# A change to a kernel

A Trainium2 kernel in Tile. Each change is traced through the code before it is run; then its result is given, and at the end why.

## The inputs

From the reference program:

~~~python
kernel_name = 'mk_adaln_ffn_d2_seqx_r4_59dd1c'
~~~

The reference program's inputs, by name, type and shape:

~~~text
x: float32 [8, 256, 512]
itok_Bx257_0_4111: int32 [8, 257]
itok_B_37_3939: int32 [8]
itok_B_0_6: int32 [8]
L0_cond_Wq: float32 [512, 512]
L0_cond_Wk: float32 [256, 512]
L0_cond_Wv: float32 [256, 512]
L0_cond_Wo: float32 [512, 512]
L0_cond_q_norm_scale: float32 [64]
L0_cond_k_norm_scale: float32 [64]
L0_cond_k_blocks: float32 [4112, 4, 16, 64]
L0_cond_v_blocks: float32 [4112, 4, 16, 64]
L0_ffn_gate_w: float32 [8, 512]
L0_ffn_W: float32 [512, 512]
L0_ffn_atoms: float32 [64, 4096]
L0_ffn_expert_atom_weights: float32 [8, 64]
L0_ffn_importance: float32 [8, 4096]
L0_ffn_mask_idx: int32 [4096]
L1_cond_W: float32 [512, 512]
L1_cond_A: float32 [8, 16, 512]
L1_cond_Bm: float32 [8, 512, 16]
L1_cond_scalings: float32 [8]
L1_ffn_gate_w: float32 [512, 8]
L1_ffn_fc1_w: float32 [8, 512, 512]
L1_ffn_fc1_b: float32 [8, 512]
L1_ffn_fc2_w: float32 [8, 512, 512]
L1_ffn_fc2_b: float32 [8, 512]
L1_ffn_alpha: float32 [8]
~~~

## The kernel

This version passes the check below. Parts that the changes do not touch are left out, as marked.

~~~python
from contextlib import ExitStack
import concourse.bass as bass
import concourse.tile as tile
from concourse import mybir
from concourse.masks import make_identity
from concourse._compat import with_exitstack
F32 = mybir.dt.float32
I32 = mybir.dt.int32
F32R = mybir.dt.float32r
BF16 = mybir.dt.bfloat16
AF = mybir.ActivationFunctionType
ALU = mybir.AluOpType
AX = mybir.AxisListType
PSUM = bass.MemoryType.PSUM
DRAM = bass.MemoryType.DRAM
P = 128
B, T, D = 8, 256, 512
N = B * T
NT = N // P
NTB = N // 512
KC = D // P
H, G, HD = 8, 4, 64
HALF = HD // 2
BLOCK, NBLK, NPOOL, WIN = 16, 257, 16 * 257, 256
NCAND = WIN // BLOCK + 1
SCALE = 256.0**-0.5
EPS = 1e-6
E = 8
NS = 4096
NSC = NS // P
ATOMS = 64
NTILE = 39
SKIP = float(1 << 20)
NEG = -1e30
HUGE = 2.0**100
# ... lines 36 to 43 left out
def two_layer_kernel(ctx: ExitStack, tc: tile.TileContext, io: dict, out: list):
    nc = tc.nc
    ctx.enter_context(nc.allow_non_contiguous_dma(reason="small index, scale and bias loads"))
    const = ctx.enter_context(tc.tile_pool(name="const", bufs=1))
    dram = ctx.enter_context(tc.tile_pool(name="dram", bufs=1, space=DRAM))
    kv_new = dram.tile([N, 3 * G * HD], F32, name="kv_new")
    delta_d = dram.tile([D * D + P, E], F32, name="delta_d")
    h_d = dram.tile([N, D], F32, name="h_d")
    g_d = dram.tile([N, D], F32, name="g_d")
    y_d = dram.tile([NTILE * P, D], F32, name="y_d")
    ident = const.tile([P, P], F32, name="ident")
# ... lines 55 to 57 left out
    def constants(tmp):
# ... lines 59 to 89 left out
        for name, sign in (("below", 1), ("above", -1)):
            tri = tmp.tile([P, P], F32, name="tri", tag="tri", bufs=2)
            nc.gpsimd.memset(tri, 1.0)
            nc.gpsimd.affine_select(
# ... lines 94 to 96 left out
                fill=0.0,
# ... lines 98 to 128 left out
    def hot_tile():
        return big.tile([P, 2 * NT, P + 3 * NTILE], BF16, name="hot", tag="big")
    def dispatch(oh, ps, tag, fill=lambda n: None, hot=None, meanwhile=lambda: None):
# ... lines 132 to 147 left out
        for k in range(4):
            src, dst = scan[k % 2], scan[1 - k % 2]
            lo = pad - (1 << k)
# ... lines 151 to 164 left out
        for k in range(3):
            src, dst = ends[k % 2], ends[1 - k % 2]
            lo = 4 - (1 << k)
# ... lines 168 to 172 left out
        slot = route.tile([P, NT, E], F32, name="slot")
        nc.vector.tensor_tensor(
            slot, earlier, base[:, None, :].to_broadcast([P, NT, E]), ALU.add
        )
        own = route.tile([P, 2, NT, E], F32, name="own", tag="own")
        nc.vector.tensor_tensor(
            own, oh, slot[:, None, :, :].to_broadcast([P, 2, NT, E]), ALU.mult
        )
        pos = route.tile([P, 2 * NT], F32, name="pos")
# ... lines 182 to 184 left out
        first = route.tile([P, 2 * NT], F32, name="first")
        nc.vector.tensor_scalar(
            first, pos, P / 2 - 0.5, MAGIC * P, ALU.subtract, ALU.add
        )
        nc.vector.tensor_scalar(first, first, MAGIC * P, None, ALU.subtract)
        first_b = route.tile([P, 2 * NT], BF16, name="first_b")
        nc.vector.tensor_copy(first_b, first)
        q = route.tile([P, 2 * NT], BF16, name="q")
        nc.vector.tensor_tensor(q, pos, first, ALU.subtract)
        fill(3)
# ... lines 195 to 198 left out
        pv = ps.tile([P, 2, NTILE], F32, name="pv", tag=tag)
        CUT = 4
        step = 2 * NT // CUT
        for k in range(CUT):
            ks = slice(k * step, (k + 1) * step)
# ... lines 204 to 210 left out
            nc.vector.tensor_tensor(
# ... lines 212 to 214 left out
                ALU.mult,
            )
            nc.scalar.activation(
                val[:, ks, 1, :], ohj[:, ks, :], AF.Copy, scale=C["row"]
# ... lines 219 to 226 left out
        for k in range(2 * NT):
            if k == NT:
                fill(1)
# ... lines 230 to 236 left out
        tok = route.tile([P, 2, NTILE], F32, name="tok")
        nc.vector.tensor_copy(tok, pv)
        tokf = route.tile([P, NTILE], F32, name="tokf")
        nc.vector.scalar_tensor_tensor(
            tokf, tok[:, 0, :], float(P), tok[:, 1, :], ALU.mult, ALU.add
        )
        src_i = keep.tile([P, NTILE], I32, name="src_i")
        nc.vector.tensor_scalar(src_i, tokf, -float(P), 0.0, ALU.add, ALU.max)
        r["src"] = src_i
        done = route.tile([P, NTILE, E], F32, name="done", tag="own")
        full = [P, NTILE, E]
        nc.vector.tensor_tensor(
            done,
            end[:, None, :].to_broadcast(full),
            C["start"][:, :, None].to_broadcast(full),
            ALU.is_le,
        )
        ef = route.tile([P, NTILE], F32, name="ef")
        nc.vector.tensor_reduce(ef, done, AX.X, ALU.add)
        e_i = keep.tile([P, NTILE], I32, name="e_i")
        nc.vector.tensor_scalar(e_i, ef, float(E - 1), None, ALU.min)
# ... lines 258 to 263 stand in the diff
        (lo_eng or nc.vector).tensor_tensor(lo, src, hi, ALU.subtract)
    def passes(ps, left, right, start=True, stop=True):
        for n, (a, b) in enumerate(((0, 0), (0, 1), (1, 0))):
            last = nc.tensor.matmul(
                ps, left[a], right[b], start=(start and n == 0), stop=(stop and n == 2)
            )
        return last
    def half_tile(pool, tag="big", name="half"):
        return pool.tile([P, 2, KC, D], F32R, name=name, tag=tag)
    def gate_weights(wg, raw, gate_name, pool, ps, tag):
        gw = pool.tile([P, KC, E], F32, name="gw")
        nc.sync.dma_start(gw, io[gate_name].rearrange("(c p) e -> p c e", p=P))
        nc.gpsimd.memset(wg.bitcast(F32), 0.0)
        pw = ps.tile([P, KC, E], F32, name="pw", tag=tag)
        for m in range(KC):
# ... lines 279 to 286 left out
        split((wg[:, :, :E], wg[:, :, E : 2 * E]), pw)
        return gw
    def logits(lg, pg, tb, sb, ps, tag, sbtag):
        g = sb.tile([2 * E, 512], F32, name="g", tag=sbtag)
        nc.vector.tensor_copy(g, pg[: 2 * E, :])
        sum_logits(lg, g, tb, ps, tag)
    def sum_logits(lg, g, tb, ps, tag):
        pl = ps.tile([P, 4, 2 * E], F32, name="pl", tag=tag)
        for t in range(4):
            nc.tensor.transpose(
                pl[:, t, :], g[:, t * P : (t + 1) * P], ident[: 2 * E, : 2 * E]
            )
        nc.vector.tensor_reduce(
            lg[:, 4 * tb : 4 * tb + 4, :],
            pl.rearrange("p t (v e) -> p t e v", v=2),
            AX.X,
            ALU.add,
        )
    big = ctx.enter_context(tc.tile_pool(name="big", bufs=8))
    keep = ctx.enter_context(tc.tile_pool(name="keep", bufs=2))
    with tc.tile_pool(name="tmp", bufs=1) as tmp:
        C = constants(tmp)
    with ExitStack() as att:
        ap = att.enter_context(tc.tile_pool(name="ap", bufs=1))
        wg0 = ap.tile([P, KC, P], F32R, name="wg0")
        NCK = 2 * WIN // P
        NW = 2 * WIN // BLOCK + 1
        NCB = B * NCAND
        kv_i = ap.tile([P, B], I32, name="kv_i")
        nc.sync.dma_start(kv_i, io["kv_lens"].partition_broadcast(P))
        kvf = ap.tile([P, B], F32, name="kvf")
        nc.vector.tensor_copy(kvf, kv_i)
        slot_i = ap.tile([P, B], I32, name="slot_i")
        nc.vector.tensor_scalar(slot_i, kv_i, 4, None, ALU.arith_shift_right)
        nc.vector.tensor_scalar(slot_i, slot_i, NBLK, None, ALU.min)
        xsrc = io["xT"].rearrange("(c p) n -> p c n", p=P)
        QTs = []
        prep = {}
        with ExitStack() as proj:
            dp = proj.enter_context(tc.tile_pool(name="dp", bufs=1))
            dw = proj.enter_context(tc.tile_pool(name="dw", bufs=2))
            xp = proj.enter_context(tc.tile_pool(name="xp", bufs=2))
            idxp = proj.enter_context(tc.tile_pool(name="idxp", bufs=1))
            wp = proj.enter_context(tc.tile_pool(name="wp", bufs=1))
            qp = proj.enter_context(tc.tile_pool(name="qp", bufs=2))
            psd = proj.enter_context(tc.tile_pool(name="psd", bufs=1, space=PSUM))
            pst = proj.enter_context(tc.tile_pool(name="pst", bufs=2, space=PSUM))
            psq = proj.enter_context(tc.tile_pool(name="psq", bufs=2, space=PSUM))
            def load_x(tb):
                x2 = big.tile([P, 2, KC, 512], F32R, name="x2", tag="big")
                for k in range(KC):
                    raw = xp.tile([P, 512], F32, name="xraw", bufs=3)
                    nc.sync.dma_start(raw, xsrc[:, k, tb * 512 : (tb + 1) * 512])
                    split(
# ... lines 341 to 345 left out
            wq = [big.tile([P, KC, 1024], F32R, name=f"wq{a}", tag="big") for a in range(2)]
            wsrc = io["wqkvT"].rearrange("(c p) o -> p c o", p=P)
            x2 = big.tile([P, 2, KC, 512], F32R, name="x2", tag="big")
            stage = [big.tile([P, 8, 512], F32, name="stage", tag="big") for _ in range(2)]
# ... lines 350 to 399 left out
            tab_i = idxp.tile([P, B, NW], I32, name="tab_i")
            for b in range(B):
                v = nc.sync.value_load(slot_i[0:1, b : b + 1], min_val=0, max_val=NBLK)
                nc.sync.dma_start(
                    tab_i[:, b, :],
                    io["table"][b : b + 1, bass.ds(v, NW)]
# ... lines 406 to 410 left out
            part_i = idxp.tile([P, B], I32, name="part_i")
            nc.gpsimd.iota(part_i, pattern=[[0, B]], base=0, channel_multiplier=1)
            low_i = idxp.tile([P, B], I32, name="low_i")
            nc.vector.tensor_scalar(low_i, kv_i, BLOCK - 1, None, ALU.bitwise_and)
# ... lines 415 to 417 left out
            d_i = idxp.tile([P, B], I32, name="d_i")
# ... lines 419 to 421 left out
            nc.vector.tensor_scalar(part_i, part_i, BLOCK - 1, None, ALU.bitwise_and)
            off = idxp.tile([P, B], F32, name="off")
            nc.vector.tensor_copy(off, part_i)
            ND = P // BLOCK + 1
            nd_i = idxp.tile([P, ND], I32, name="nd_i")
# ... lines 427 to 437 left out
            mine = idxp.tile([P, B, NCK, ND], F32, name="mine")
            for c in range(NCK):
                c0 = c * P // BLOCK
                nc.vector.tensor_tensor(
                    mine[:, :, c, :], dth, tab[:, :, c0 : c0 + ND], ALU.mult
                )
            krow = ap.tile([P, B, NCK], F32, name="krow")
            nc.vector.tensor_reduce(krow, mine, AX.X, ALU.add)
            nc.vector.scalar_tensor_tensor(
                krow,
                krow,
                float(BLOCK),
                off[:, :, None].to_broadcast([P, B, NCK]),
                ALU.mult,
                ALU.add,
            )
            j_i = idxp.tile([P, B, NCAND], I32, name="j_i")
            nc.gpsimd.iota(
                j_i, pattern=[[T, B], [BLOCK, NCAND]], base=0, channel_multiplier=0
            )
            cand16 = idxp.tile([P, B, NCAND], F32, name="cand16")
            nc.vector.tensor_scalar(
                cand16, tab[:, :, WIN // BLOCK :], float(BLOCK), None, ALU.mult
# ... lines 461 to 465 left out
            nc.vector.tensor_scalar(clast, cand16, float(BLOCK - 1), None, ALU.add)
            nc.vector.scalar_tensor_tensor(
                clast[:, :, NCAND - 1], low, -1.0, cand16[:, :, NCAND - 1], ALU.add, ALU.add
            )
            FAR = float(1 << 17)
            shift = ap.tile([P, B, NCAND], F32, name="shift")
            nc.vector.tensor_copy(shift, j_i)
            nc.vector.scalar_tensor_tensor(
                shift, shift, FAR, cand16, ALU.add, ALU.subtract
            )
            nc.vector.tensor_tensor(
                shift, shift, low[:, :, None].to_broadcast([P, B, NCAND]), ALU.subtract
            )
            cfirst_r = cfirst.rearrange("p b j -> p (b j)")
            clast_r = clast.rearrange("p b j -> p (b j)")
            shift_r = shift.rearrange("p b j -> p (b j)")
# ... lines 482 to 490 stand in the diff
                    )
# ... lines 492 to 497 stand in the diff
                nc.vector.tensor_scalar(
                    has[:, 0, :], w, 0.5, SKIP, ALU.is_gt, ALU.mult
                )
                nc.vector.tensor_tensor(
                    has[:, 0, :], has[:, 0, :], krow[:, b, :], ALU.add
                )
                nc.vector.tensor_scalar(
                    idx_old[:, b, :], has[:, 0, :], 0.0, None, ALU.max
                )
                nc.vector.tensor_scalar(
                    has[:, 1, :], w, 0.5, SKIP, ALU.is_lt, ALU.mult
                )
                nc.vector.tensor_tensor(w, w, krow[:, b, :], ALU.add)
                nc.vector.tensor_scalar(w, w, -FAR, 0.0, ALU.add, ALU.max)
                nc.vector.tensor_tensor(idx_new[:, b, :], w, has[:, 1, :], ALU.add)
# ... lines 513 to 517 left out
            def delta_base(i):
                k, half = i // 2, (i % 2) * D // 2
                if i == 0:
                    nc.sync.dma_start(w0, io["w0T"].rearrange("(c p) o -> p c o", p=P))
                if half == 0:
                    w0e.append(big.tile([P, D, E], F32, name="w0e", tag="big"))
                for r in range(half, half + D // 2, P):
                    nc.scalar.copy(
# ... lines 526 to 530 left out
            def delta_mix():
                eaw = dp.tile([E, 2, ATOMS], F32, name="eaw")
                nc.sync.dma_start(eaw[:, 0, :], io["eaw"])
                imp = dp.tile([P, NSC, E], F32, name="imp")
                nc.sync.dma_start(imp, io["impT"].rearrange("(k p) e -> p k e", p=P))
# ... lines 536 to 538 left out
                nc.scalar.activation(
                    eaw[:, 0, :], eaw[:, 0, :], AF.Exp, bias=emx, accum_out=esm
                )
                nc.vector.reciprocal(esm, esm)
                nc.vector.tensor_scalar(eaw[:, 0, :], eaw[:, 0, :], esm, None, ALU.mult)
                nc.vector.tensor_copy(eaw[:, 1, :], eaw[:, 0, :])
                pe = psd.tile([P, E], F32, name="pe", tag="pd")
                nc.tensor.transpose(
                    pe, eaw.rearrange("e a k -> e (a k)"), ident[:E, :E]
                )
                mix = dp.tile([P, 2, E], F32R, name="mix")
                split((mix[:, 0, :], mix[:, 1, :]), pe)
                nc.scalar.activation(imp, imp, AF.Exp, scale=-1.0)
# ... lines 552 to 554 left out
            def delta_weights():
                mix, imp = prep["mix"], prep["imp"]
                pw = psd.tile([P, NSC, 2 * E], F32, name="pw", tag="pd")
                raw = big.tile([P, NS], F32, name="atoms_raw", tag="big")
                two = big.tile([P, NS], F32R, name="atoms_two", tag="big")
                for q in range(2):
                    qs = slice(q * NS // 2, (q + 1) * NS // 2)
                    for a in range(2):
                        nc.sync.dma_start(
                            raw[a * ATOMS : (a + 1) * ATOMS, qs], io["atoms"][:, qs]
                        )
                    nc.scalar.copy(two[:, qs], raw[:, qs])
                    nc.gpsimd.tensor_tensor(
                        two[ATOMS:, qs], raw[ATOMS:, qs], two[ATOMS:, qs], ALU.subtract
                    )
                    for k in range(q * NSC // 2, (q + 1) * NSC // 2):
# ... lines 571 to 577 left out
                weighted = dp.tile([P, NSC, E], F32, name="weighted")
# ... lines 579 to 584 left out
                nc.vector.tensor_tensor(weighted, weighted, imp, ALU.mult)
# ... lines 586 to 622 left out
                    same = dw.tile([P, P], BF16, name="same", bufs=3)
# ... lines 624 to 668 left out
            def add_delta(k):
                nc.gpsimd.indirect_dma_start(
                    out=delta_d,
                    out_offset=bass.IndirectOffsetOnAxis(
                        ap=prep["put"][:, k : k + 1], axis=0
                    ),
                    in_=prep["sums"][:, k, :],
                    in_offset=None,
                    bounds_check=D * D + P - 1,
                    compute_op=ALU.add,
                )
            delta_mix()
            NH = H + G
# ... lines 682 to 695 left out
            def project(i, heads, x2):
                h0, h1 = heads
                tb, cols = i // 4, slice((i % 4) * P, (i % 4) * P + P)
# ... lines 699 to 723 left out
                nc.vector.tensor_tensor(
# ... lines 725 to 727 left out
                    ALU.mult,
                )
                gc = gains[tb][:, :, i % 4]
                qb = qp.tile([P, NH, HD], F32, name="qb")
                for n, (lo, hi) in enumerate(((0, H), (H, NH))):
                    if lo < h0 or hi > h1:
                        continue
                    full = [P, hi - lo, HD]
                    nc.gpsimd.tensor_tensor(
                        qb[:, lo:hi, :],
                        qn[:, lo:hi, :],
                        gc[:, 1, n, None, :].to_broadcast(full),
                        ALU.mult,
                    )
                    nc.vector.tensor_tensor(
                        row[:, lo:hi, :],
                        qn[:, lo:hi, :],
                        gc[:, 0, n, None, :].to_broadcast(full),
                        ALU.mult,
                    )
                nc.vector.tensor_tensor(
                    row[:, hs, lo_], row[:, hs, lo_], qb[:, hs, hi_], ALU.subtract
                )
                last = nc.vector.tensor_tensor(
                    row[:, hs, hi_], row[:, hs, hi_], qb[:, hs, lo_], ALU.add
                )
                if h1 == NH:
                    rows_i = kv_new[i * P : (i + 1) * P, :]
                    twice = rows_i[:, : 2 * G * HD].rearrange("p (g v d) -> p g v d", v=2, d=HD)
                    for v in range(2):
                        nc.scalar.dma_start(twice[:, :, v, :], row[:, H:NH, :])
                    nc.scalar.dma_start(
                        rows_i[:, 2 * G * HD :],
                        row[:, NH:, :].rearrange("p h d -> p (h d)"),
                    )
                if h0 > 0:
                    return last
                q2 = qp.tile([P, H, 2, HD], F32R, name="q2")
                split(
# ... lines 767 to 770 left out
                for u in range(2):
# ... lines 772 to 778 left out
                    nc.scalar.copy(QTs[tb][:, 4 * u : 4 * u + 4, cols], pt)
                return last
            with tc.manual_schedule(engines={mybir.EngineType.Pool}):
                for i in range(NT):
                    tb = i // 4
                    if i % 4 == 0:
                        if i > 0:
                            x2 = x_next
                        rotation(tb)
                        QTs.append(big.tile([P, H, 512], F32R, name="QT", tag="big"))
                    last = project(i, (0, NH) if tb < NTB - 1 else (H, NH), x2)
                    with tc.issue_after(last.ins):
                        if i < 2 * KC:
                            delta_base(i)
                        if i == 1:
                            wo_raw = stage[1][:, KC:]
                            nc.sync.dma_start(wo_raw, io["wo"].rearrange("(c p) o -> p c o", p=P))
                            gate_weights(wg0, wo_raw, "gate0T", wp, psd, "pd")
# ... lines 797 to 799 left out
                            delta_places()
                        if i % 4 == 2 and i < NT - 2:
                            x_next = load_x(tb + 1)
                        if 4 <= i < 8:
                            sum_same(i - 4)
                        if i >= 8:
                            add_delta(i - 8)
                        if i == 9 or i == 11:
                            find_rows((i - 9) // 2, idxp, "m")
                for i in range(NT - 4, NT):
                    project(i, (0, H), x2)
        kvp = att.enter_context(tc.tile_pool(name="kvp", bufs=8))
        wop = att.enter_context(tc.tile_pool(name="wop", bufs=1))
        bp = att.enter_context(tc.tile_pool(name="bp", bufs=2))
        sp = att.enter_context(tc.tile_pool(name="sp", bufs=2))
        route = att.enter_context(tc.tile_pool(name="route", bufs=1))
        ps_o = att.enter_context(tc.tile_pool(name="ps_o", bufs=3, space=PSUM))
        ps_p = att.enter_context(tc.tile_pool(name="ps_p", bufs=2, space=PSUM))
        ps_s = att.enter_context(tc.tile_pool(name="ps_s", bufs=3, space=PSUM))
        WU = 3 * P
        band = wop.tile([P, WU], F32, name="band")
        nc.gpsimd.memset(band, 0.0)
        nc.gpsimd.affine_select(
            out=band,
            in_=band,
            compare_op=ALU.is_gt,
            fill=NEG,
            base=0,
            pattern=[[1, WU]],
            channel_multiplier=-1,
        )
        nc.gpsimd.affine_select(
            out=band,
            in_=band,
            compare_op=ALU.is_ge,
            fill=NEG,
            base=WIN,
# ... lines 837 to 1029 stand in the diff
        nc.vector.tensor_scalar(co0[:, 0, :], co0[:, 1, :], 1.0, None, ALU.add)
        nc.vector.reciprocal(co0[:, 0, :], co0[:, 0, :])
# ... lines 1032 to 1038 stand in the diff
    held = cs.enter_context(tc.tile_pool(name="held", bufs=1))
    def transposed(src, dst, cols):
        pt = ps_t.tile([P, KC, P], F32, name="pt", tag="pt")
        for k in range(KC):
            nc.tensor.transpose(pt[:, k, :], src[:, k * P : (k + 1) * P], ident)
        split((dst[:, 0, :, cols], dst[:, 1, :, cols]), pt)
    def load_delta(k):
        raw = big2.tile([P, E, D], F32, name="raw", tag="big")
        hi = big.tile([P, E, D], F32R, name="hi", tag="big")
        lo = big.tile([P, E, D], F32R, name="lo", tag="big")
        flat = raw.rearrange("p e r -> p (e r)")
        nc.sync.dma_start(flat, dsrc[k])
        split((hi, lo), flat.rearrange("p (r e) -> p e r", e=E))
        return hi, lo
    PIECE = 2
    def load_raw(src, k, pool, eng):
        raw = pool.tile([P, E, D], F32R, name="raw", tag="big")
        for e in range(0, E, PIECE):
            last = eng.dma_start(raw[:, e : e + PIECE].bitcast(F32), src[k][:, e : e + PIECE])
        return raw, last
    def split_raw(raw, lo_eng=None):
        hi = big.tile([P, E, D], F32R, name="hi", tag="big")
        for e in range(0, E, PIECE):
            es = slice(e, e + PIECE)
            split((hi[:, es], raw[:, es]), raw[:, es].bitcast(F32), lo_eng)
        return hi, raw
    def slot_tile(r, j):
        t = rows.tile([P, D + 8], F32, name="hs", tag="hs", bufs=4)
# ... lines 1067 to 1081 stand in the diff
            hs, at = slot_tile(r, j)
            fetch(j, hs)
            hT = rows.tile([P, 2, KC, P], F32R, name="slotT", bufs=GROUP)
            transposed(hs, hT, slice(0, P))
            v = nc.tensor.value_load(at, min_val=0, max_val=E - 1)
            py = ps_m.tile([P, D], F32, name="py", tag="pm")
            todo.append((j, hT, v, py, at))
        for k in range(KC):
            for j, hT, v, py, at in todo:
                last = passes(
                    py,
                    (hT[:, 0, k, :], hT[:, 1, k, :]),
                    [part[:, bass.ds(v, 1), :] for part in parts[k]],
                    start=(k == 0),
                    stop=(k == KC - 1),
                )
            if after_chunk:
                after_chunk(k)
        for j, hT, v, py, at in todo:
            finish(j, py, at)
        return last
    def condition_weights():
        c = {}
        raw = big2.tile([P, 2 * KC, D], F32, name="w1_raw", tag="big")
        nc.sync.dma_start(raw[:, :KC], io["w1T"].rearrange("(c p) o -> p c o", p=P))
        nc.sync.dma_start(raw[:, KC:], io["w1"].rearrange("(c p) o -> p c o", p=P))
        w1 = half_tile(big2, name="w1")
        split((w1[:, 0], w1[:, 1]), raw[:, :KC])
        c["w1"] = w1
        c["raw"] = raw[:, KC:]
        for name, src in (("b", "b_rows"), ("a", "aT"), ("bT", "bT")):
            t = held.tile([P, D], F32, name=f"{name}_raw")
            c[name] = t
            if name == "bT":
                nc.sync.dma_start(t, io[src])
            else:
                nc.sync.dma_start(
                    t.rearrange("p (c r) -> p c r", c=KC),
                    io[src].rearrange("(c p) r -> p c r", p=P),
                )
        ad_i = held.tile([P, B], I32, name="ad_i")
        nc.sync.dma_start(ad_i, io["adapter_idx"].partition_broadcast(P))
        adf = held.tile([P, B], F32, name="adf")
        nc.vector.tensor_copy(adf, ad_i)
        own_i = held.tile([P, 1], I32, name="own_i")
# ... lines 1127 to 1131 left out
        nc.sync.dma_start(scal, io["scal_rows"])
        use = held.tile([P, B], F32, name="use")
        nc.vector.tensor_scalar(use, adf, own, scal, ALU.is_equal, ALU.mult)
# ... lines 1135 to 1137 left out
        for n in range(2):
            nc.sync.dma_start(out[n][N:, :], zrow[:, n * D // 2 : (n + 1) * D // 2])
        return c
    dsrc = delta_d[: D * D, :].rearrange("(c p r) e -> c p (r e)", p=P, r=D)
    fc = {n: io[f"{n}_w"].rearrange("e (c p) o -> c p e o", p=P) for n in ("fc1", "fc2")}
# ... lines 1143 to 1145 left out
    with ExitStack() as moe:
        GROUP = 4
        rows = moe.enter_context(tc.tile_pool(name="rows0", bufs=3))
        ps_m = moe.enter_context(tc.tile_pool(name="ps_m0", bufs=6, space=PSUM))
        ps_t = moe.enter_context(tc.tile_pool(name="ps_t0", bufs=2, space=PSUM))
        def fetch_h(j, hs):
            gathered(hs, h_d, r0["src"][:, j : j + 1], N - 1)
        def put_y(j, py, at):
            yrow = rows.tile([P, D], F32, name="yrow")
            nc.any.tensor_copy(yrow, py)
            nc.sync.dma_start(y_d[j * P : (j + 1) * P, :], yrow)
        parts = [load_delta(k) for k in range(KC)]
        for n, js in enumerate(groups(GROUP, 0)):
            if n == 8:
                cond = condition_weights()
            last = expert_products(r0, js, fetch_h, parts, put_y)
        with tc.issue_after(last.ins):
# ... lines 1163 to 1177 left out
    route = cs.enter_context(tc.tile_pool(name="route1", bufs=1))
# ... lines 1179 to 1181 left out
    ps_a = cs.enter_context(tc.tile_pool(name="ps_a1", bufs=3, space=PSUM))
# ... lines 1183 to 1187 left out
    lg1 = route.tile([P, NT, E], F32, name="lg")
    x1Ts, xas = [], []
    xa_all = big.tile([P, NTB, 2, 512], F32R, name="xa_all", tag="big")
    pend = {}
    def fetch(i):
        if i % 4 == 0:
            pend["x1T"] = half_tile(big, name="x1T")
            pend["yas"] = big.tile([P, 8, D], F32, name="yas", tag="big")
# ... lines 1196 to 1202 left out
    def combine(i, xt, yas):
# ... lines 1204 to 1214 left out
        cols = slice((i % 4) * P, (i % 4 + 1) * P)
        hi, lo = (x1Ts[i // 4][:, a, :, cols] for a in range(2))
# ... lines 1217 to 1239 left out
    def gate(tb):
        x1T, xa = x1Ts[tb], xas[tb]
        pg = ps_a.tile([P, 512], F32, name="pg", tag="pa")
# ... lines 1243 to 1253 left out
    def condition(i):
        pc = ps_m.tile([P, D], F32, name="pcond", tag="pm")
        x1T, xa = x1Ts[i // 4], xas[i // 4]
        cols = slice((i % 4) * P, (i % 4 + 1) * P)
# ... lines 1258 to 1270 left out
    engines = {
# ... lines 1272 to 1276 left out
    cs.enter_context(tc.manual_schedule(engines=engines))
    if True:
        got = [fetch(i) for i in range(AHEAD)]
        lo = None
        for i in range(NT + 4):
            if i < NT:
                if i + AHEAD < NT:
                    got.append(fetch(i + AHEAD))
                last, lo = lo, combine(i, *got[i])
# ... lines 1286 to 1289 left out
            tb = i // 4 - 1
# ... lines 1291 to 1307 left out
    def take_weights(k):
        raw, _ = load_raw(fc["fc1"], k, big if k else big2, nc.gpsimd if k < 2 else nc.sync)
        hi = big.tile([P, E, D], F32R, name="hi", tag="big")
# ... lines 1311 to 1316 left out
        for _ in range(min(n, len(pieces))):
            split(*pieces.pop(0))
    def fill(n):
        nonlocal filled
        for i in range(filled, filled + n):
            condition(i)
            split_pieces(1)
        filled += n
# ... lines 1325 to 1388 left out
    with ExitStack() as moe:
# ... lines 1390 to 1394 left out
            return big2.tile([P, E, D], F32, name=name, tag="big")
# ... lines 1396 to 1410 left out
        def fetch_g(j, gs):
            last = gathered(gs, g_d, r1["src"][:, j : j + 1], N - 1)
# ... lines 1413 to 1425 left out
        def add_y(j, py, at):
            yw = biased(py, at, b2)
            nc.scalar.activation(yw, yw, AF.Copy, scale=wslot[:, j : j + 1])
            for c in range(2):
                cs = slice(c * D // 2, (c + 1) * D // 2)
                nc.gpsimd.indirect_dma_start(
                    out=out[c],
                    out_offset=bass.IndirectOffsetOnAxis(ap=dst_i[:, j : j + 1], axis=0),
                    in_=yw[:, cs],
                    in_offset=None,
                    bounds_check=N + P - 1,
# ... lines 1437 to 1441 left out
        def next_weights(k):
            parts2.append(split_raw(raws[k]))
            if k + 1 < KC:
                raw, last = load_raw(fc["fc2"], k + 1, big, nc.sync)
# ... lines 1446 to 1485 left out
):
# ... lines 1487 to 1534 left out
    io = {
# ... lines 1536 to 1546 left out
    return np.concatenate(halves, axis=1).reshape(B, T, D)
~~~

## The check

Each version is built for the chip and then run in the instruction-level simulator with its race detector on. The run must end, and the outputs must be finite and agree with the reference within bounds. A version can fail by a data race, a semaphore race, a deadlock, NaN or inf, wrong values, a read of memory that it has not written, or a refusal by the build. The simulator fills memory that was never written with NaN and refuses most reads of bytes that still belong to an earlier tile. Tile gives a tile its slot at its first write; tiles of one tag take their slots in the order in which the code first writes them, while other ready work may be reordered; a deadlock over slots is found when the kernel is built.

## Change 1, to the kernel above

~~~diff
--- before.py
+++ after.py
@@ -258,6 +258,15 @@
         r["expert"] = e_i
         r.update(pos=pos, tok=tok, tokf=tokf, ohq=ohq, ohj=ohj, val=val, hot=hot)
         return r
+    def gathered(t, table, idx, last):
+        return nc.gpsimd.indirect_dma_start(
+            out=t,
+            out_offset=None,
+            in_=table,
+            in_offset=bass.IndirectOffsetOnAxis(ap=idx, axis=0),
+            bounds_check=last,
+            oob_is_err=False,
+        )
     def split(dst, src, lo_eng=None):
         hi, lo = dst
         nc.scalar.copy(hi, src)
@@ -482,9 +491,12 @@
             win = ap.tile([P, B, NCK], F32, name="win")
             idx_old = ap.tile([P, B, NCK], I32, name="idx_old")
             idx_new = ap.tile([P, B, NCK], I32, name="idx_new")
-            def find_rows(b, pool, tag):
-                m = pool.tile([P, NCK, NCB], F32, name="m", tag=tag)
-                for c in range(NCK):
+            found = {}
+            def find_rows(b, pool, tag, part=None):
+                if part in (None, 0):
+                    found[b] = pool.tile([P, NCK, NCB], F32, name="m", tag=tag, bufs=1)
+                m = found[b]
+                for c in range(NCK) if part is None else range(part, min(part + 1, NCK)):
                     row = krow[:, b, c : c + 1]
                     nc.vector.scalar_tensor_tensor(
                         m[:, c, :], clast_r, row, shift_r, ALU.is_ge, ALU.mult
@@ -492,6 +504,8 @@
                     nc.vector.scalar_tensor_tensor(
                         m[:, c, :], cfirst_r, row, m[:, c, :], ALU.is_le, ALU.mult
                     )
+                if part is not None and part < NCK:
+                    return
                 w = win[:, b, :]
                 nc.vector.tensor_reduce(w, m, AX.X, ALU.max)
                 has = ap.tile([P, 2, NCK], F32, name="has", bufs=2)
@@ -837,193 +851,250 @@
             pattern=[[-1, WU]],
             channel_multiplier=1,
         )
-        key_i = bp.tile([P, 2 * WIN], I32, name="key_i", tag="outside", bufs=1)
+        key_i = sp.tile([P, 2 * WIN], I32, name="key_i", tag="hrow")
         nc.gpsimd.iota(key_i, pattern=[[1, 2 * WIN]], base=-WIN, channel_multiplier=0)
-        keyf = wop.tile([P, 2 * WIN], F32, name="keyf")
-        nc.vector.tensor_copy(keyf, key_i)
+        keyf = wop.tile([P, 2, 2 * WIN], F32, name="keyf")
         edge = wop.tile([P, 2, B], F32, name="edge")
-        nc.vector.tensor_scalar(edge[:, 0, :], kvf, -HUGE, None, ALU.mult)
-        nc.vector.tensor_scalar(
-            edge[:, 1, :], kvf, float(1 - NBLK * BLOCK), HUGE, ALU.add, ALU.mult
-        )
+        for n, (scale, last) in enumerate(((HUGE, 0.0), (-HUGE, float(1 - NBLK * BLOCK)))):
+            nc.vector.tensor_scalar(keyf[:, n, :], key_i, scale, None, ALU.mult)
+            nc.vector.tensor_scalar(edge[:, n, :], kvf, last, scale, ALU.add, ALU.mult)
         woT_raw = big.tile([P, KC, D], F32, name="woT_raw", tag="big")
         nc.sync.dma_start(woT_raw, io["woT"].rearrange("(c p) o -> p c o", p=P))
         woT = half_tile(big, name="woT")
-        split((woT[:, 0], woT[:, 1]), woT_raw)
-        def gather(b):
-            kvs = []
-            for c in range(NCK):
-                kv = kvp.tile([P, 3 * G * HD], F32, name="kv")
-                for table, idx, last in (
-                    (io["cache"], idx_old, NPOOL * BLOCK - 1),
-                    (kv_new, idx_new, N - 1),
-                ):
-                    nc.gpsimd.indirect_dma_start(
-                        out=kv,
-                        out_offset=None,
-                        in_=table,
-                        in_offset=bass.IndirectOffsetOnAxis(
-                            ap=idx[:, b, c : c + 1], axis=0
-                        ),
-                        bounds_check=last,
-                        oob_is_err=False,
+        att.enter_context(
+            tc.manual_schedule(
+                engines={
+                    mybir.EngineType.PE,
+                    mybir.EngineType.DVE,
+                    mybir.EngineType.Activation,
+                    mybir.EngineType.Pool,
+                }
+            )
+        )
+        steps = [(b, t, u) for b in range(B) for t in range(T // P) for u in range(2)]
+        NH4 = 4 * len(steps)
+        LAG = 4
+        kv_of, ks_of, mask_of, e_of, pT_of, po_of = {}, {}, {}, {}, {}, {}
+        oTs = []
+        lg0 = route.tile([P, NT, E], F32, name="lg")
+        def gather(b, chunks, new):
+            for c in chunks:
+                if not new:
+                    kv_of.setdefault(b, []).append(kvp.tile([P, 3 * G * HD], F32, name="kv"))
+                if new:
+                    gathered(kv_of[b][c], kv_new, idx_new[:, b, c : c + 1], N - 1)
+                else:
+                    gathered(
+                        kv_of[b][c], io["cache"], idx_old[:, b, c : c + 1], NPOOL * BLOCK - 1
                     )
-                kvs.append(kv)
-            return kvs
-        def key_stack(kvs):
-            KS = big.tile([P, 2, G, 2 * WIN], F32R, name="KS", tag="big")
-            for c in range(NCK):
-                pk = ps_o.tile([P, G, P], F32, name="pk", tag="ps_o")
-                for g in range(G):
-                    nc.tensor.transpose(pk[:, g, :], kvs[c][:, g * P : (g + 1) * P], ident)
-                split([KS[:, a, :, c * P : (c + 1) * P] for a in range(2)], pk)
-            return KS
+        slot_work = {}
+        now = 0
+        def later(n, f):
+            slot_work.setdefault(now + n, []).append(f)
+        def split_later(dst, src):
+            hi, lo = dst
+            later(1, lambda: nc.scalar.copy(hi, src))
+            later(2, lambda: nc.vector.tensor_tensor(lo, src, hi, ALU.subtract))
+        def key_stack(b, c):
+            if c == 0:
+                ks_of[b] = big.tile([P, 2, G, 2 * WIN], F32R, name="KS", tag="big")
+            pk = ps_o.tile([P, G, P], F32, name="pk", tag="ps_o")
+            for g in range(G):
+                nc.tensor.transpose(pk[:, g, :], kv_of[b][c][:, g * P : (g + 1) * P], ident)
+            split_later([ks_of[b][:, a, :, c * P : (c + 1) * P] for a in range(2)], pk)
         def masks(b):
-            mask = bp.tile([P, T // P, WU], F32, name="mask")
-            for n, s in enumerate((-HUGE, HUGE)):
-                outside = bp.tile([P, 2 * WIN], F32, name="outside", bufs=1)
-                nc.scalar.activation(
-                    outside, keyf, AF.Relu, bias=edge[:, n, b : b + 1], scale=s
-                )
-                for t in range(T // P):
-                    nc.gpsimd.tensor_tensor(
-                        mask[:, t, :],
-                        mask[:, t, :] if n else band,
-                        outside[:, t * P : t * P + WU],
-                        ALU.subtract,
-                    )
-            return mask
-        def scores(b, t, u, KS, mask):
+            mask_of[b] = bp.tile([P, T // P, WU], F32, name="mask")
+            near = bp.tile([P, 2 * WIN], F32, name="near", bufs=1)
+            nc.vector.tensor_scalar(
+                near, keyf[:, 0, :], edge[:, 0, b : b + 1], 0.0, ALU.add, ALU.min
+            )
+            nc.vector.scalar_tensor_tensor(
+                near, keyf[:, 1, :], edge[:, 1, b : b + 1], near, ALU.add, ALU.min
+            )
+            for t in range(T // P):
+                nc.gpsimd.tensor_tensor(
+                    mask_of[b][:, t, :], band, near[:, t * P : t * P + WU], ALU.add
+                )
+        def scores(s):
+            n, h = divmod(s, 4)
+            b, t, u = steps[n]
+            e = e_of[s] = sp.tile([P, WU], F32, name="e", bufs=LAG + 1)
+            mn = sp.tile([P, 1], F32, name="mn", bufs=LAG + 1)
+            sm = sp.tile([P, 1], F32, name="sm", bufs=LAG + 1)
             cols = slice((b % 2) * T + t * P, (b % 2) * T + (t + 1) * P)
-            e = sp.tile([P, 4, WU], F32, name="e")
-            mn = sp.tile([P, 4], F32, name="mn", bufs=3)
-            sm = sp.tile([P, 4], F32, name="sm", bufs=3)
-            for h in range(4):
-                ps = ps_s.tile([P, WU], F32, name="ps")
-                for a in range(2):
-                    nc.tensor.matmul(
-                        ps,
-                        QTs[b // 2][:, 4 * u + h, cols],
-                        KS[:, a, 2 * u + h // 2, t * P : t * P + WU],
-                        start=(a == 0),
-                        stop=(a == 1),
-                    )
-                nc.vector.tensor_tensor_reduce(
-                    e[:, h, :],
+            ps = ps_s.tile([P, WU], F32, name="ps")
+            for a in range(2):
+                nc.tensor.matmul(
                     ps,
-                    mask[:, t, :],
+                    QTs[b // 2][:, 4 * u + h, cols],
+                    ks_of[b][:, a, 2 * u + h // 2, t * P : t * P + WU],
+                    start=(a == 0),
+                    stop=(a == 1),
+                )
+            later(
+                1,
+                lambda: nc.vector.tensor_tensor_reduce(
+                    e,
+                    ps,
+                    mask_of[b][:, t, :],
                     -SCALE,
                     -NEG,
                     ALU.add,
                     ALU.min,
-                    mn[:, h : h + 1],
-                )
-                nc.scalar.activation(
-                    e[:, h, :],
-                    e[:, h, :],
+                    mn,
+                ),
+            )
+            later(
+                2,
+                lambda: nc.scalar.activation(
+                    e,
+                    e,
                     AF.Exp,
-                    bias=mn[:, h : h + 1],
+                    bias=mn,
                     scale=-1.0,
-                    accum_out=sm[:, h : h + 1],
-                )
+                    accum_out=sm,
+                ),
+            )
+            later(3, lambda: shares(e, sm))
+        def shares(e, sm):
             nc.vector.reciprocal(sm, sm)
-            for h in range(4):
-                nc.vector.tensor_scalar(
-                    e[:, h, :], e[:, h, :], sm[:, h : h + 1], None, ALU.mult
-                )
-            return e
-        def values(b, t, u, e, kvs, oTh):
-            pT = sp.tile([P, 2, 3, 2, P], F32, name="pT")
-            for h in range(4):
-                pp = ps_p.tile([P, 3, P], F32, name="pp")
-                for c in range(3):
-                    nc.tensor.transpose(
-                        pp[:, c, :], e[:, h, c * P : (c + 1) * P], ident
-                    )
-                nc.scalar.copy(pT[:, h // 2, :, h % 2, :], pp)
+            nc.vector.tensor_scalar(e, e, sm, None, ALU.mult)
+        def turned(s):
+            n, h = divmod(s, 4)
+            if h == 0:
+                pT_of[n] = sp.tile([P, 2, 3, 2, P], F32, name="pT")
+            pp = ps_p.tile([P, 3, P], F32, name="pp")
+            for c in range(3):
+                nc.tensor.transpose(pp[:, c, :], e_of[s][:, c * P : (c + 1) * P], ident)
+            e_of.pop(s)
+            later(1, lambda: nc.scalar.copy(pT_of[n][:, h // 2, :, h % 2, :], pp))
+        def values(n):
+            b, t, u = steps[n]
+            if n % 8 == 0:
+                oTs.append(half_tile(big, name="oTh"))
             po = ps_o.tile([P, 2 * P], F32, name="po", tag="ps_o")
             for c in range(3):
                 for r in range(2):
                     v0 = 2 * G * HD + (2 * u + r) * HD
                     nc.tensor.matmul(
                         po[r * HD : (r + 1) * HD, :],
-                        kvs[t + c][:, v0 : v0 + HD],
-                        pT[:, r, c].rearrange("p h q -> p (h q)"),
+                        kv_of[b][t + c][:, v0 : v0 + HD],
+                        pT_of[n][:, r, c].rearrange("p h q -> p (h q)"),
                         start=(c == 0),
                         stop=(c == 2),
                     )
             cols = slice((b % 2) * T + t * P, (b % 2) * T + (t + 1) * P)
-            split(
-                [oTh[:, a, 2 * u : 2 * u + 2, cols] for a in range(2)],
+            split_later(
+                [oTs[-1][:, a, 2 * u : 2 * u + 2, cols] for a in range(2)],
                 po.rearrange("p (h q) -> p h q", h=2),
             )
-        lg0 = route.tile([P, NT, E], F32, name="lg")
-        def out_block(tb, oTh, logit):
-            if logit:
-                pg = ps_o.tile([P, 512], F32, name="pg", tag="ps_o")
-                for k in range(KC):
-                    for a in range(2):
-                        nc.tensor.matmul(
-                            pg,
-                            wg0[:, k, :],
-                            oTh[:, a, k, :],
-                            start=(k + a == 0),
-                            stop=(k + a == KC),
-                        )
-                logits(lg0, pg, tb, sp, ps_o, "ps_o", "hrow")
-            else:
-                for t in range(4):
-                    ph = ps_o.tile([P, D], F32, name="ph", tag="ps_o")
-                    cols = slice(t * P, (t + 1) * P)
-                    for k in range(KC):
-                        passes(
-                            ph,
-                            (oTh[:, 0, k, cols], oTh[:, 1, k, cols]),
-                            (woT[:, 0, k, :], woT[:, 1, k, :]),
-                            start=(k == 0),
-                            stop=(k == KC - 1),
-                        )
-                    hrow = sp.tile([P, D], F32, name="hrow", tag="hrow")
-                    nc.any.tensor_copy(hrow, ph)
-                    nc.sync.dma_start(
-                        h_d[tb * 512 + t * P : tb * 512 + (t + 1) * P, :], hrow
+        def gate_block(tb):
+            pg = ps_o.tile([P, 512], F32, name="pg", tag="ps_o")
+            for k in range(KC):
+                for a in range(2):
+                    nc.tensor.matmul(
+                        pg,
+                        wg0[:, k, :],
+                        oTs[tb][:, a, k, :],
+                        start=(k + a == 0),
+                        stop=(k + a == KC),
                     )
-        steps = [(b, t, u) for b in range(B) for t in range(T // P) for u in range(2)]
-        kv_of, ks_of, mask_of, e_of = {}, {}, {}, {}
-        oTs = []
-        def prepare(b):
-            ks_of[b] = key_stack(kv_of[b])
-            mask_of[b] = masks(b)
-        def begin(n):
-            b, t, u = steps[n]
-            part = n % 4
-            if n == 0:
-                kv_of[0] = gather(0)
-                prepare(0)
-            if part == 0 and b + 1 < B:
-                kv_of[b + 1] = gather(b + 1)
-            if part == 1 and b + 2 < B:
-                find_rows(b + 2, sp, "hrow")
-            if part == 2 and b + 1 < B:
-                prepare(b + 1)
-            if 8 + n < NSC:
-                add_delta(8 + n)
-            e_of[n] = scores(b, t, u, ks_of[b], mask_of[b])
-        with tc.manual_schedule(engines={mybir.EngineType.Pool}):
-            begin(0)
-            for n, (b, t, u) in enumerate(steps):
-                if n + 1 < len(steps):
-                    begin(n + 1)
-                if b % 2 == 0 and t == 0 and u == 0:
-                    oTs.append(half_tile(big, name="oTh"))
-                values(b, t, u, e_of.pop(n), kv_of[b], oTs[-1])
-                if b % 2 == 1 and t == 1 and u == 1:
-                    out_block(b // 2, oTs[-1], True)
-                    if b // 2 > 0:
-                        out_block(b // 2 - 1, oTs[-2], False)
+            g = sp.tile([2 * E, 512], F32, name="g", tag="hrow")
+            later(1, lambda: nc.scalar.copy(g, pg[: 2 * E, :]))
+            return g
+        wo_done = 0
+        wo_ps = {}
+        def put_row(ph, i):
+            hrow = sp.tile([P, D], F32, name="hrow", tag="hrow")
+            nc.scalar.copy(hrow, ph)
+            nc.sync.dma_start(h_d[i * P : (i + 1) * P, :], hrow)
+        def wo_parts(n):
+            nonlocal wo_done
+            for m in range(wo_done, wo_done + n):
+                i, k = divmod(m, KC)
+                oT = oTs[i // 4]
+                cols = slice((i % 4) * P, (i % 4 + 1) * P)
+                if k == 0:
+                    wo_ps[i] = ps_o.tile([P, D], F32, name="ph", tag="ps_o")
+                passes(
+                    wo_ps[i],
+                    (oT[:, 0, k, cols], oT[:, 1, k, cols]),
+                    (woT[:, 0, k, :], woT[:, 1, k, :]),
+                    start=(k == 0),
+                    stop=(k == KC - 1),
+                )
+                if k == KC - 1:
+                    later(1, lambda i=i: put_row(wo_ps.pop(i), i))
+            wo_done += n
+        def between(b, i):
+            nb = b + 1
+            if i in GATHER_AT and 0 < b and nb < B:
+                for chunks, new in GATHER_AT[i]:
+                    gather(nb, chunks, new)
+            if i == 8 and nb < B:
+                masks(nb)
+            if i in STACK_AT and nb < B:
+                key_stack(nb, STACK_AT[i])
+            if i in FIND_AT and b + 2 < B:
+                find_rows(b + 2, sp, "found", FIND_AT[i])
+            if i in (5, 9, 13):
+                add_delta(8 + 3 * b + i // 4 - 1)
+            tb = b // 2 - 1
+            if tb >= 0:
+                if b % 2 == 0:
+                    if i == 9:
+                        pend["g"] = gate_block(tb)
+                    if i == 14:
+                        sum_logits(lg0, pend["g"], tb, ps_o, "ps_o")
+                if tb < 2 and (i % 2 == 0 or i == 15) and wo_done < 4 * KC * (tb + 1):
+                    wo_parts(1)
+        GATHER_AT = {1: [([0], False)], 6: [([1, 2, 3], False), (range(NCK), True)]}
+        FIND_AT = {2: 0, 3: 1, 5: 2, 7: 3, 9: 4}
+        STACK_AT = {10: 0, 12: 1, 13: 2, 15: 3}
+        pend = {}
+        def slot(n):
+            nonlocal now
+            now = n
+            for f in slot_work.pop(n, []):
+                f()
+        gather(0, range(NCK), False)
+        gather(0, range(NCK), True)
+        masks(0)
+        split((woT[:, 0], woT[:, 1]), woT_raw)
+        for c in range(NCK):
+            key_stack(0, c)
+            slot(now + 1)
+        gather(1, range(NCK), False)
+        gather(1, range(NCK), True)
+        slot(now + 1)
+        first = now + 1
+        for s in range(NH4 + LAG + 6):
+            slot(first + s)
+            if s < NH4:
+                scores(s)
+            t = s - LAG
+            if 0 <= t < NH4:
+                turned(t)
+            if t >= 5 and (t - 5) % 4 == 0 and (t - 5) // 4 < len(steps):
+                values((t - 5) // 4)
+            if s < NH4:
+                between(*divmod(s, 16))
+        slot(now + 1)
+        slot(now + 1)
+        pend["g"] = gate_block(NTB - 1)
+        slot(now + 1)
+        wo_parts(KC)
+        slot(now + 1)
+        sum_logits(lg0, pend["g"], NTB - 1, ps_o, "ps_o")
+        assert not slot_work
+        def fill(n):
+            for _ in range(n):
+                wo_parts(KC)
+                slot(now + 1)
         nc.vector.tensor_scalar(lg0, lg0, 50.0, -50.0, ALU.min, ALU.max)
         oh0, top0 = top2(lg0, "0")
-        r0 = dispatch(oh0, ps_o, "ps_o")
+        fill(1)
+        r0 = dispatch(oh0, ps_o, "ps_o", fill)
         co0 = keep.tile([P, 2, NT], F32, name="co0")
         nc.vector.tensor_tensor(co0[:, 1, :], top0[:, 1, :], top0[:, 0, :], ALU.subtract)
         nc.scalar.activation(co0[:, 1, :], co0[:, 1, :], AF.Exp)
@@ -1032,7 +1103,7 @@
         nc.vector.tensor_tensor(co0[:, 1, :], co0[:, 1, :], co0[:, 0, :], ALU.mult)
         pos0_i = keep.tile([P, 2 * NT], I32, name="pos0_i")
         nc.vector.tensor_copy(pos0_i, r0["pos"])
-        out_block(NTB - 1, oTs[-1], False)
+        fill(NT - wo_done // KC)
     big2 = ctx.enter_context(tc.tile_pool(name="big2", bufs=2))
     slots = ctx.enter_context(tc.tile_pool(name="slots", bufs=1))
     cs = ctx.enter_context(ExitStack())
@@ -1067,15 +1138,6 @@
         at = t[0:1, D : D + 1].bitcast(I32)
         nc.gpsimd.tensor_copy(at, r["expert"][0:1, j : j + 1])
         return t[:, :D], at
-    def gathered(t, table, idx, last):
-        return nc.gpsimd.indirect_dma_start(
-            out=t,
-            out_offset=None,
-            in_=table,
-            in_offset=bass.IndirectOffsetOnAxis(ap=idx, axis=0),
-            bounds_check=last,
-            oob_is_err=False,
-        )
     def expert_products(r, js, fetch, parts, finish, after_chunk=None):
         todo = []
         for j in js:
~~~

### Trace

1. The diff, hunk by hunk.
   - `gathered` moves up unchanged (last hunk removes the old place).
   - `find_rows` gains `part`. Tile "m" gets bufs=1, held in `found[b]`; NCK=4.
   - `key_i` goes to sp tag "hrow", `keyf` becomes [P,2,512], and `edge` is recomputed.
   - Attention runs under `manual_schedule` for PE, DVE, Activation and Pool.
   - Work is cut into slots through `later`, `slot` and `split_later`. `turned`, `gate_block`, `wo_parts` and `between` are new; `scores` and `values` are rewritten. They use tags "ps_o" (3 banks), "pp" (2), "ps" (3), "big" (8), "kv" (8), and e/mn/sm with 5 each.
   - `dispatch` receives `fill`; the final `out_block` becomes `fill(NT - wo_done // KC)`.

2. `gathered` is defined before its uses, with the same arguments. It closes at once.

3. `find_rows`: parts 0..3 each run `range(part, min(part + 1, NCK))`, one chunk, and return. Part 4 gives `range(4, 4)` and falls through to the reduction. `FIND_AT = {2: 0, 3: 1, 5: 2, 7: 3, 9: 4}` therefore writes all four columns before `tensor_reduce(w, m, ...)`. Rows for b+2 are finished in b at i=9. Their gather is in b+1 at i=1 and 6. Rows 0 and 1 come from the projection loop. Closed.

4. Masks: `near` is min(HUGE*key + HUGE*kv, 0), then min with -HUGE*key - HUGE*(kv+1-4112). The old code subtracted Relu of the negatives of both; adding one minimum gives the same finite/large pattern. `key_i` is written by iota before `keyf` is. `near` is SBUF, so `nc.gpsimd.tensor_tensor` is legal. Closed.

5. Closures: do delayed lambdas see changed variables? `scores`, `turned`, `split_later` and `gate_block` are functions, so each call has its own `b, t, e, n, h, hi, lo, src`. `put_row` binds `i=i`. `mask_of[b]` is never overwritten. Closed.

6. Slot clock. `now` starts at 0. The four `key_stack(0, c)` calls run at now 0..3 with slots 1..4 between, and `slot(5)` runs the last subtraction. Then first = 6 and the loop uses `slot(first + s)`. Below, s is the loop index; work queued with `later(k)` at s runs at the start of s+k.

7. kv slots: gather(b+1) chunk 0 at i=1 takes chunk 0 of b-1. Its last use is values(4(b-1)+1), with s = 4n+9 = 16b-3, already past. Chunks 1..3 go at i=6; their last reader values(4b-1) is at s = 16b+5, which is i=5. Closed.

8. "big": at s=32 four QT, woT, two KS and oTs[0] would be eight, with QT0 last read at s=31. oTs[1] is first written after values(8), s=41. oTs[2] follows values(16), s=73, after QT1's last read at s=63. oTs[3] comes at s=105, after QT2's at s=95. No ninth is needed. `woT_raw` is released by its split. Closed.

9. Data order for out parts: values(7) is at s=37 and its split ends at s=39. `gate_block(0)` is at b=2, i=9, s=41. `wo_parts` at s=32 reads columns of b=0, t=0 only, written long before. Closed.

10. PSUM tag "ps_o", three slots. Lifetimes:
   - po and pk end with `later(2, ... nc.vector.tensor_tensor(lo, src, hi, ALU.subtract))`, a DVE read two slots on.
   - pg ends one slot on, by ACT.
   - ph is opened at `if k == 0` and stays open over four `wo_parts(1)`, then is read by `put_row` one slot later.
   - pl is transposed and reduced at once in `sum_logits`.

   `values` runs when s%4 == 1, so i = 1, 5, 9, 13. `STACK_AT = {10: 0, 12: 1, 13: 2, 15: 3}`.

11. Trips of b=2 (s=32..47, tb=0, wo_done=0). `wo_parts(1)` runs at even i: m=0,1,2,3 at i=0,2,4,6, so row 0 is complete and evacuated at i=7. Then m=4 at i=8 opens ph for row 1, m=5 is at i=10, m=6 at i=12, and m=7 at i=14 closes it. At i=9 ph, po and pg are live: three. At i=10 pg is read at the start, leaving ph, po and pk: three. At i=12 ph and pk(3,1) are live.

12. i=13 (s=45): `values(9)` opens po, then `key_stack(3, 2)` opens a pk while ph row 1 and pk(3,1) are still held. That is four. Is this a deadlock? pk(3,1) is freed by the DVE subtraction at the start of s=46. Ahead of it on DVE are the score reduction of s=44 and the `shares` of s=43, and neither needs PE work behind the blocked transposes. Its ACT copy is at the start of s=45. DVE reaches it, so PE is only delayed. Closed, but all three slots are then occupied.

13. i=14 (s=46). The start of the slot has freed pk(3,1). Still held are:
   - ph row 1, missing m=7;
   - po of values(9), whose subtraction is queued for s=47;
   - pk(3,2), whose subtraction is also queued for s=47.

   In `between`, the line `if i == 14: sum_logits(lg0, pend["g"], tb, ps_o, "ps_o")` stands before `wo_parts(1)`. It creates pl with tag "ps_o". Its first `nc.tensor.transpose(pl[:, t, :], ...)` needs a fourth slot.

14. Who can free one?
   - ph row 1 needs `passes` for m=7 on PE, behind the pl transposes, then `put_row` at s=47.
   - po and pk(3,2) each need a DVE subtraction emitted at s=47. Before these, DVE has `nc.vector.tensor_reduce(lg[...], pl.rearrange(...))` from s=46, which needs the pl transposes.

   `manual_schedule` names both PE and DVE, so neither engine's later work is taken ahead. The cycle is: pl transposes (PE) wait for a slot; the slot waits for the subtraction (DVE) or m=7 (PE); the subtraction waits behind the reduce of pl; the reduce waits for the pl transposes.

15. Could a copy on ACT suffice to free po? The ACT copy at s=46 is only the first reader; `lo` still reads `src`, the PSUM view, so the release must wait for it. Could another tag or bank serve? The pool is `tc.tile_pool(name="ps_o", bufs=3, space=PSUM)`, and every one of these tiles carries tag "ps_o". ps_p and ps_s fill the other five banks. The cycle stands.

16. Remaining places. `gate_block`'s g is first written at s=42 and read at s=46, while "hrow" has two buffers and `put_row` uses one at s=39, before it. The next `put_row` is at s=47. Fine. b=1 has no out parts and no pl, so nothing stalls earlier. b=4 would repeat the pattern (m=16 at i=0). In the tail, `fill` opens and closes one ph per turn of its loop, so it stays within three. SBUF: five e tiles of 1536 B replace two of 6144 B, while `keyf` grows by 2 KiB and "found" adds 2176 B, so the total does not grow.

17. Weighing: arithmetic, indices, kv and big slots all close. The one fault is the ps_o cycle at b=2, i=14. It follows from fixed program order on PE and DVE, so it is met on every schedule. It is met while the kernel is built, since slot deadlocks are found then. The forecast is a deadlock over PSUM slots, before any numeric comparison.

Verdict before the run: it deadlocks (chance of passing: 8 in 100).

### Result

The version deadlocked.

~~~text
DeadlockException: Deadlock detected!
Tile kv_3228 (needed by I-3231, InstDMACopy from kernel.py::262) is waiting for a slot of tag 'kv' (without tag= or offset=, a tile's tag is its name) of pool 'kvp' (bufs=8); all of that tag's slots are held by kv_2422, kv_2426, kv_2430, kv_2696, kv_2802, kv_2806, kv_2810, kv_3119.
Tile pl_3038 (needed by I-3039, InstMatmult from kernel.py::305) is waiting for a slot of tag 'ps_o' of pool 'ps_o' (bufs=3); all of that tag's slots are held by ph_2872, pk_3012, po_3005.
If the tiles on a line above must be live at the same time, raise bufs= for their tag or give some of them another tag.
  line 1605, in kernel: with tile.TileContext(nc, schedule_with_timeline_sim=True) as tc:
~~~

## Trying a fix

Steps 13 and 14 found this: `pl_3038` is the tile of `sum_logits` at b=2, i=14, and `ph_2872`, `pk_3012`, `po_3005` are the three holders. `kv_3228` waits behind the stalled PE. The repair needs a trip with a slot free; i=11 has one.

~~~diff
--- before.py
+++ after.py
@@ -1045,5 +1045,5 @@
                     if i == 9:
                         pend["g"] = gate_block(tb)
-                    if i == 14:
+                    if i == 11:
                         sum_logits(lg0, pend["g"], tb, ps_o, "ps_o")
                 if tb < 2 and (i % 2 == 0 or i == 15) and wo_done < 4 * KC * (tb + 1):
~~~

At i=11 the subtraction for po of `values(9)` has been emitted, so only ph and the pk of i=10 are held; pl is third and its reduce follows at once, before the pk of i=12. The ACT copy of g stands at i=10. The same holds at b=4, and b=6 has no ph. i=13 still waits briefly for a slot that DVE frees. Remaining risk: the left-out lines of `dispatch` around `fill`, or a fault hidden until now. Chance of passing: 79 in 100.

The patched version passed the check.

The pass confirms that draining pg's copy g at i=11 removes the deadlock, and that the tail with `fill` builds and runs; it was not run on a chip. The forecast named the wrong po: the one whose subtraction is emitted at the start of i=11 belongs to `values(8)`, which runs at i=9, while `values(9)` runs only at i=13. The count of two held slots before pl stands. This cures the fault: pl now finds a slot before the crowded i=13 and i=14. It gives up only three trips of distance between `gate_block` and `sum_logits`. All three "ps_o" slots are in use at i=11, so no margin is gained.

## Why change 1 failed

The deciding rule, from the message and the code: when all of its tag's `bufs` slots are held, a tile waits at its first write until one is released, and if the release of every one of them stands behind that write on fixed engine orders, none ever comes. Before the change, only Pool was under `manual_schedule` here, and `out_block` ran all the passes of a ph in one go, so no half-finished row stayed open across the transposes into pl.

On a chip. The build stops while the instructions are being ordered, so no program exists and nothing reaches a chip.

The trace in hindsight. The verdict was right. Steps 11 to 14 decided it by counting live "ps_o" tiles, and step 14 closed the cycle across PE and DVE; these steps hold. In step 16, "it stays within three" for the tail rests partly on left-out lines of `dispatch`, and the failing version never got there. The remark that b=4 would repeat the pattern was not seen in the failing run, which stopped earlier. The patched version moves `sum_logits` at b=4 as well. Its pass settles the tail, kv, "big" and arithmetic doubts for the check.

To carry over. When a change interleaves work in hand-fixed engine order, list for each slot of the schedule every live tile of each PSUM tag, from first write to last delayed read. Check that whatever frees a slot does not stand behind the waiting write on any fixed queue.
